# A change to a kernel

A Trainium2 kernel in raw Bass. Each change is traced through the code before it is run; then its result is given, and at the end why.

## The kernel

This version passes the check below. Parts that the changes do not touch are left out, as marked.

~~~python
from contextlib import ExitStack
import concourse.bass as bass
from concourse import mybir
F32 = mybir.dt.float32
I32 = mybir.dt.int32
BF16 = mybir.dt.bfloat16
ALU = mybir.AluOpType
ACT = mybir.ActivationFunctionType
AX = mybir.AxisListType
P = 128
NEG = -9.0e15
EPS = 1e-5
# ... lines 13 to 19 left out
SORTED = 48
TIES = 24
OPEN = 256
def scope(nc, ctx):
    def sb(name, shape, dt=F32):
        return ctx.enter_context(nc.sbuf_tensor(name, shape, dt))
    def ps(name, shape, dt=F32):
        return ctx.enter_context(nc.psum_tensor(name, shape, dt))
    def sem(name):
        return ctx.enter_context(nc.semaphore(name))
# ... lines 30 to 50 left out
def while_over(eng, flag, least, times, body):
# ... lines 52 to 54 left out
    with eng.If(eng.snap(flag) > least):
        with eng.Fori(0, side):
            with eng.If(eng.snap(flag) > least):
                with eng.Fori(0, side):
                    with eng.If(eng.snap(flag) > least):
                        with eng.Fori(0, side):
                            with eng.If(eng.snap(flag) > least):
                                body()
# ... lines 63 to 69 stand in the diff
        self.width = width
        self.scalars = sb("scalars", [P, len(self.NAMES), 2])
# ... lines 72 to 92 left out
    def one(self, name, k):
        return self.scalars[:, self.NAMES.index(name), k:k + 1]
# ... lines 95 to 101 left out
    def sort_tops(self, eng, n_seg):
        def tops(k):
            return self.cand[k][:, 0:n_seg, :].rearrange("p a b -> p (a b)")
# ... lines 105 to 117 left out
        eng.tensor_copy(self.both("whole"), self.both("total"))
    def solve_sorted(self, eng):
        both, one = self.both, self.one
        last, tau = self.sorted[:, :, SORTED - 1], self.sorted[:, :, SORTED]
        tops = [self.sorted[:, k, 0:SORTED] for k in range(2)]
# ... lines 123 to 148 left out
        both, one = self.both, self.one
# ... lines 150 to 157 left out
        step = FIRST_STEP
# ... lines 159 to 244 left out
        eng.tensor_scalar(both("scale"), both(strict), 2.0 ** -24, 1.0 - 2.0 ** -24, ALU.mult, ALU.add)
# ... lines 246 to 252 left out
        def one(name):
            return self.one(name, k)
# ... lines 255 to 274 left out
        step = FIRST_STEP
# ... lines 276 to 319 left out
        eng.tensor_scalar(one("scale"), one("strict"), 2.0 ** -24, 1.0 - 2.0 ** -24, ALU.mult, ALU.add)
# ... lines 321 to 349 left out
        eng.match_replace(out=self.work[:, :], in_to_replace=self.hits[:, 8 * n:8 * n + 8], in_values=src,
                          imm_value=BIG_E)
    def drop_ties(self, eng):
        eng.match_replace(out=self.work[:, ::-1], in_to_replace=self.drops[:, :], in_values=self.work[:, ::-1],
                          imm_value=-1.0)
# ... lines 355 to 358 left out
    def select(self, eng, k, e_pad, kind, flag, regs, both_ways):
        def another():
            self.another_round(eng, k, e_pad[:, 0:self.width])
            spread_flags(eng, [self.round])
            load_flag(eng, self.round, flag, regs)
        def more_ties():
# ... lines 365 to 372 left out
            load_flag(eng, self.round, flag, regs)
        def divide():
            if both_ways:
                self.find_drops(eng, k)
            self.find_ties(eng, k)
            self.mark_ties(eng, 0, e_pad)
# ... lines 379 to 385 stand in the diff
                self.mark_ties(eng, 0, e_pad)
            eng.drain()
            if both_ways:
                self.drop_ties(eng)
            with eng.If(eng.snap(flag) > 1):
# ... lines 391 to 412 left out
def layer0(nc, d, dims, H, ident):
    N, NP, T = dims
    PAIRS = T // 2
    CH = 512
    SEGS = [-(-NP // g) for g in SEG]
    NC = -(-NP // CH)
# ... lines 419 to 424 stand in the diff
        sb, ps, sem = scope(nc, ctx)
        qT = sb("qT", [DA, NP])
        kT = sb("kT", [P, NP])
        XT = sb("XT", [P, NP])
        XR = [sb(f"XR{i}", [P, T, P + 1]) for i in range(3)]
        adj = [sb(f"adj{i}", [P, NP]) for i in range(2)]
        e = [[sb(f"e{b}{k}", [P, NP + 8]) for k in range(2)] for b in range(2)]
# ... lines 432 to 439 stand in the diff
        W3T = sb("W3T", [P, DA])
# ... lines 441 to 450 stand in the diff
        accA = ps("accA", [P, P])
        xz = ps("xz", [P, 4, P])
        xt, zp = xz[:, 0:2, :], xz[:, 2:4, :]
# ... lines 454 to 456 left out
        adj_loaded = [sem(f"l0_adj_loaded{i}") for i in range(2)]
        adj_free = sem("l0_adj_free")
# ... lines 459 to 462 left out
        e_ready = sem("l0_e_ready")
        flags_ready, flagT_ready = sem("l0_flags_ready"), sem("l0_flagT_ready")
# ... lines 465 to 478 stand in the diff
        def seq(step, p, slot):
            return (p + step * PAIRS) * 2 + slot
        def over_pairs(eng, pair, tail=1):
            with eng.Fori(0, (PAIRS - tail) // 2) as pp:
                pair(pp * 2, 0, tail)
# ... lines 484 to 489 stand in the diff
            @block.sync
            def _(eng):
                eng.dma_start(XR[0][:, :, 0:P], d["x_rows"]).then_inc(loaded, 16)
                eng.dma_start(H[:, :, :], d["x_rows"]).then_inc(loaded, 16)
                eng.dma_start(XT[:, :], d["x_t"]).then_inc(loaded, 16)
                eng.dma_start(W1T[:, :], d["W1T"]).then_inc(loaded, 16)
                eng.dma_start(W2T[:, :], d["W2T"]).then_inc(loaded, 16)
# ... lines 497 to 511 stand in the diff
                eng.drain()
                eng.affine_select(out=ident[:, :], in_=ident[:, :], compare_op=ALU.not_equal, fill=1.0,
                                  base=0, pattern=[[-1, P]], channel_multiplier=1)
                eng.drain()
                eng.sem_inc(consts, 1)
                eng.wait_ge(loaded, 16 * N_LOADS)
                for step in range(2):
                    eng.wait_ge(lg_free, 2 + step * STEP_CH + PROJ)
                    def give_q(p, k):
                        eng.wait_ge(qs_free, seq(step, p, k) + 1)
# ... lines 522 to 564 stand in the diff
                eng.sem_inc(qs_free, 2)
                eng.sem_inc(wT_free, 2)
                eng.wait_ge(loaded, 16 * N_LOADS)
# ... lines 568 to 574 stand in the diff
                        eng.wait_ge(lg_free, n + 1)
                        eng.matmul(lg[n % 2][0:DA, 0:rhs.shape[1]], lhsT, rhs, start=True, stop=True)\
                           .then_inc(lg_ready, 1)
                    def logits(p, k):
                        eng.wait_ge(qs_ready, seq(step, p, k) + 1)
                        for c in range(NC):
                            n = chunk(step, p, k, c)
                            bank = chunk(step, 0, k, c) % 2
                            sl = cols(c, N)
                            eng.wait_ge(lg_free, n + 1)
                            eng.matmul(lg[bank][:, 0:sl.stop - sl.start], qs[k][:, :], kT[:, sl],
# ... lines 586 to 611 stand in the diff
                        def turn(c):
                            sl = cols(c)
                            for j in range(sl.start // P, sl.stop // P):
                                o = j * P - sl.start
                                mm = eng.transpose(tr[(k * NC + c) % 2][:, o:o + P],
                                                   e[b][k][:, j * P:(j + 1) * P], ident[:, :])
                            mm.then_inc(tr_ready, 1)
                        turn(0)
                        for c in range(NC):
# ... lines 621 to 623 left out
                            if c == 0:
                                eng.wait_ge(rowA_ready, t + 1)
                            sl = cols(c)
                            for j in range(sl.start // P, sl.stop // P):
                                o = j * P - sl.start
                                mm = eng.matmul(accA[:, :], wT[(k * NC + c) % 2][:, o:o + P], xa[:, j, 0:P],
                                                start=(j == 0), stop=(j == T - 1))
                            if c == NC - 1:
                                mm.then_inc(accA_ready, 1)
                                eng.drain()
                                eng.sem_inc(wT_free, 1)
# ... lines 635 to 667 stand in the diff
                        eng.wait_ge(lg_free, 2 + step * STEP_CH + c + 1)
                        project(1, W2T[:, :], h1[:, cols(c)], c)
                    for c in range(NC):
                        project(2, W3T[:, :], XT[:, cols(c)], c)
                    eng.wait_ge(lg_free, 2 + step * STEP_CH + PROJ)
                    for p in range(2):
                        logits(p, 0)
# ... lines 675 to 686 stand in the diff
                        eng.wait_ge(lg_ready, n + 1)
                        sl = cols(c)
                        eng.activation(dst[:, sl], lg[n % 2][0:DA, 0:sl.stop - sl.start], ACT.Copy)\
                           .then_inc(lg_free, 1)
                    def copy_logits(p, b, k):
                        for c in range(NC):
                            sl = cols(c, N)
                            eng.wait_ge(lg_ready, chunk(step, p, k, c) + 1)
                            eng.activation(e[b][k][:, sl], lg[chunk(step, 0, k, c) % 2][:, 0:sl.stop - sl.start],
                                           ACT.Copy).then_inc(lg_free, 1)
                    def exps(p, b, k):
                        eng.wait_ge(negmax_ready, seq(step, p, k) + 1)
                        eng.activation(e[b][k][:, 0:N], e[b][k][:, 0:N], ACT.Exp, bias=negmax[k],
                                       accum_out=total[k])
                    def exp_tops(p):
                        eng.wait_ge(tops_ready, turn_of(step, p) + 1)
                        for k in range(2):
                            tops = (find.sorted[:, k, :] if step == 0 else
                                    find.cand[k][:, 0:SEGS[1], :].rearrange("p a b -> p (a b)"))
# ... lines 706 to 717 stand in the diff
                            sl = cols(c)
                            n = t * NC + c
                            eng.wait_ge(tr_ready, n + 1)
                            eng.wait_ge(wT_free, n + 1)
                            eng.activation(wT[(k * NC + c) % 2][:, 0:sl.stop - sl.start],
# ... lines 723 to 759 stand in the diff
                            project(which, dst, c)
                    for k in range(2):
                        copy_logits(0, 0, k)
                    for k in range(2):
                        exps(0, 0, k)
# ... lines 765 to 771 stand in the diff
                kinds = [eng.alloc_register(f"tile_flag{k}") for k in range(2)]
# ... lines 773 to 776 left out
                find.set_constants(eng)
# ... lines 778 to 780 left out
                eng.sem_inc(zeroed, 1)
                for step in range(2):
                    def tops(p, b, k):
                        eng.wait_ge(lg_free, 2 + chunk(step, p, k, NC - 1) + 1)
                        eng.memset(gate[:, :], 0.0)
                        segment_tops(eng, e[b][k][:, 0:N], N, find.cand[k], SEG[step])
                        eng.drain()
                        eng.tensor_reduce(rowmax[k], find.cand[k][:, 0:SEGS[step], 0], AX.X, ALU.max)
                        eng.drain()
                        eng.tensor_scalar(negmax[k], rowmax[k], -1.0, None, ALU.mult).then_inc(negmax_ready, 1)
                    def give_tops():
# ... lines 792 to 794 left out
                        eng.sem_inc(tops_ready, 1)
                    def search(p):
                        eng.wait_ge(e_ready, turn_of(step, p) + 1)
                        eng.memset(gate[:, :], 0.0)
                        if step == 0:
                            find.solve_sorted(eng)
                        else:
                            find.solve_halving(eng, SEGS[1])
                        eng.sem_inc(flags_ready, 1)
                    def read_flags(p):
                        eng.wait_ge(flagT_ready, turn_of(step, p) + 1)
                        eng.tensor_reduce(find.flag_int[:, :], flagT[:, :, :], AX.X, ALU.max)
                        eng.drain()
                        for k in range(2):
                            eng.reg_load(kinds[k], find.flag_int[0:1, k:k + 1])
# ... lines 810 to 850 stand in the diff
    eng.tensor_reduce(stat[:, :], x[:, :, :], AX.X, ALU.add)
# ... lines 852 to 860 left out
    eng.tensor_scalar(stat[:, :], stat[:, :], 1.0 / P, EPS, ALU.mult, ALU.add).then_inc(var_ready, 1)
# ... lines 862 to 870 left out
def normalize(nc, d, dims, H):
    N, NP, T = dims
    with ExitStack() as ctx:
        sb, ps, sem = scope(nc, ctx)
# ... lines 875 to 903 left out
def graph_sums(nc, d, dims, H, ident, diag, epm, negs):
    N, NP, T = dims
    HEADS = 3
    BUFS = 4
    with ExitStack() as ctx:
        sb, ps, sem = scope(nc, ctx)
# ... lines 910 to 912 left out
        adj = [sb(f"g_adj{i}", [P, NP]) for i in range(BUFS)]
# ... lines 914 to 917 left out
        WT = sb("gat_WT_s", [P, HEADS, P])
        av = sb("gat_a_s", [P, HEADS, 2])
        V = sb("V", [P, 3, HEADS])
# ... lines 921 to 933 left out
        adj_loaded = [sem(f"g_adj_loaded{i}") for i in range(BUFS)]
        adj_free = sem("g_adj_free")
# ... lines 936 to 943 left out
        NC = -(-T // 4)
# ... lines 945 to 950 left out
        with nc.Block() as block:
            @block.sync
            def _(eng):
                eng.dma_start(WT[:, :, :], d["gat_WT"]).then_inc(loaded, 16)
                eng.dma_start(av[:, :, :], d["gat_a"]).then_inc(loaded, 16)
                def load(r, q):
                    t = r * BUFS + q
                    eng.wait_ge(adj_free, t + 1)
                    eng.dma_start(adj[q][:, :], d["adjT"][bass.ds(t * P, P), :]).then_inc(adj_loaded[q], 16)
# ... lines 960 to 964 left out
            def _(eng):
                eng.sem_inc(adj_free, BUFS)
                eng.sem_inc(mask_free, 2)
                for c in range(NC):
                    if c >= 2:
                        eng.wait_ge(hT_ready, c - 1)
                    for j in range(4 * c, min(4 * c + 4, T)):
                        mm = eng.transpose(tp[c % 2][:, (j % 4) * P:(j % 4 + 1) * P], H[:, j, :], ident[:, :])
                    mm.then_inc(hT_turned, 1)
                eng.wait_ge(loaded, 32)
                for h in range(HEADS):
                    mm = eng.matmul(vp[:, h, :], WT[:, h, :], av[:, h, :], start=True, stop=True)
                mm.then_inc(v_summed, 1)
                eng.wait_ge(hT_ready, NC)
                eng.wait_ge(v_ready, 1)
                for j in range(T):
                    mm = eng.matmul(yp[:, j, :], hT[:, j * P:(j + 1) * P], V[:, :, :].rearrange("p a b -> p (a b)"),
                                    start=True, stop=True)
                mm.then_inc(y_summed, 1)
                eng.wait_ge(y_ready, 1)
                eng.wait_ge(ones_ready, 1)
                def tile(r, q):
# ... lines 987 to 989 left out
                    for j in range(T):
                        mm = eng.matmul(sp[k], H[:, j, :], adj[q][:, j * P:(j + 1) * P],
                                        start=(j == 0), stop=(j == T - 1))
                    mm.then_inc(adj_free, 1)
# ... lines 994 to 1001 left out
                    eng.sem_inc(sums_ready, 1)
                    eng.sem_inc(mask_free, 1)
                over_tiles(eng, tile)
            @block.scalar
            def _(eng):
                eng.sem_inc(sums_copied, 2)
                for c in range(NC):
                    n = min(512, NP - c * 512)
                    eng.wait_ge(hT_turned, c + 1)
                    eng.activation(hT[:, c * 512:c * 512 + n], tp[c % 2][:, 0:n], ACT.Copy).then_inc(hT_ready, 1)
                def copy_sums(r, q):
# ... lines 1013 to 1018 left out
                    eng.sem_inc(sums_copied, 1)
                over_tiles(eng, copy_sums)
            @block.vector
            def _(eng):
                eng.memset(ones[:, :], 1.0).then_inc(ones_ready, 1)
                eng.wait_ge(v_summed, 1)
                for part in range(3):
                    mm = eng.tensor_copy(V[:, part, :], vp[:, :, part % 2])
                mm.then_inc(v_ready, 1)
# ... lines 1028 to 1061 left out
def attention(nc, d, dims, H, ident, epm, negs):
    N, NP, T = dims
    HEADS = 3
    PAIRS = T // 2
    NC = -(-NP // 512)
    PER_PAIR = 2 * HEADS * NC
    BANKS = 6
    RING = 6
    LEAD = BANKS - 1
    order = [(k, h) for k in range(2) for h in range(HEADS)]
    with ExitStack() as ctx:
        sb, ps, sem = scope(nc, ctx)
        EB = sb("EB", [P, 2 * HEADS, NP])
        adj = [sb(f"a_adj{i}", [P, NP]) for i in range(2)]
        adjT = sb("a_adjT", [P, NP])
# ... lines 1077 to 1079 left out
        W = sb("gat_W_s", [P, HEADS, P])
# ... lines 1081 to 1083 left out
        negmax = [sb(f"a_negmax{i}", [P, 1]) for i in range(HEADS)]
        den = [sb(f"a_den{i}", [P, 1]) for i in range(HEADS)]
        inv = [sb(f"a_inv{i}", [P, 1]) for i in range(HEADS)]
        rows = sb("a_rows", [P, P])
# ... lines 1088 to 1096 left out
        adj_loaded = [sem(f"a_adj_loaded{i}") for i in range(2)]
# ... lines 1098 to 1102 left out
        inv_ready = sem("a_inv_ready")
# ... lines 1104 to 1118 left out
        def seq(p, n):
            return p * 2 * HEADS + n
        def chunk(p, g):
            return p * PER_PAIR + g
        def over_pairs(eng, pair):
            pair(0, True, False)
            with eng.Fori(1, PAIRS - 1) as p:
                pair(p, False, False)
            pair(PAIRS - 1, False, True)
# ... lines 1128 to 1194 left out
                def turn_rows(p, n):
                    q = seq(p, n)
                    eng.wait_ge(rows_ready, q + 1)
                    if order[n][1] == 0:
                        eng.wait_ge(sup_copied, p * 2 + order[n][0])
                    eng.wait_ge(rowsT_ready, q)
                    eng.transpose(rt, rows[:, :], ident[:, :]).then_inc(rt_ready, 1)
# ... lines 1202 to 1211 left out
                def pair(p, first, last):
                    for g in range(PER_PAIR):
                        n, c = g // NC, g % NC
                        if g + LEAD < PER_PAIR or not last:
                            turn(p, g + LEAD, first and g + LEAD < PER_PAIR, c == 0 and not (first and g == 0))
                        before = None if first and n == 0 else (p, n - 1) if n else (p - 1, len(order) - 1)
                        if before is not None and c == 3:
                            turn_rows(*before)
                        if before is not None and c == NC - 1:
                            project(*before)
                        eng.wait_ge(pT_ready, chunk(p, g) + 1)
                        if c == 0 and before is not None:
                            eng.wait_ge(rows_ready, seq(p, n))
                        for j in blocks(c):
                            mm = eng.matmul(acc[:, :], pT[g % RING][:, (j % 4) * P:(j % 4 + 1) * P],
                                            H[:, j, :], start=(j == 0), stop=(j == T - 1))
                        mm.then_inc(acc_ready if c == NC - 1 else pT_free, 1)
# ... lines 1229 to 1249 left out
                def copy_rows(p, n):
                    eng.wait_ge(acc_ready, seq(p, n) + 1)
                    eng.wait_ge(inv_ready, seq(p, n) + 1)
                    eng.activation(rows[:, :], acc[:, :], ACT.Copy, scale=inv[order[n][1]][:, :])\
                       .then_inc(rows_ready, 1)
# ... lines 1255 to 1267 left out
                def pair(p, first, last):
                    for n in range(len(order)):
                        before = None if first and n == 0 else (p, n - 1) if n else (p - 1, len(order) - 1)
                        if before is not None:
                            copy_rows(*before)
                        if n + 2 < len(order) or not last:
                            exp(p, n + 2)
                        if before is not None:
                            copy_turned(*before)
# ... lines 1277 to 1347 left out
                def pair(p, first, last):
                    for n in range(len(order)):
                        if n + 2 < len(order) or not last:
                            logits(p, n + 2, first and n == 0)
                        inverse(p, n)
                        weigh(p, n, first)
# ... lines 1354 to 1356 left out
def gates_and_output(nc, d, dims, H, ident, diag):
    N, NP, T = dims
    PAIRS = T // 2
    G = 4
    with ExitStack() as ctx:
        sb, ps, sem = scope(nc, ctx)
# ... lines 1363 to 1397 left out
        with nc.Block() as block:
# ... lines 1399 to 1430 left out
            def _(eng):
                eng.wait_ge(loaded, 16 * 12)
                eng.wait_ge(ones_ready, 1)
                def sums(p, b):
# ... lines 1435 to 1438 left out
                    RZ, NN = slice(0, 2 * P), slice(2 * P, 3 * P)
# ... lines 1440 to 1508 left out
def program(nc, d, dims):
    N, NP, T = dims
    with ExitStack() as ctx:
        sb, ps, sem = scope(nc, ctx)
        H = sb("H", [P, T, P])
        ident = sb("ident", [P, P])
# ... lines 1515 to 1522 left out
def kernel(x, adj, L0_gnn_W1, L0_gnn_W2, L0_gnn_W3, L0_gnn_U1, L0_gnn_U2, L0_gnn_ln_g, L0_gnn_ln_b,
# ... lines 1524 to 1529 left out
    N, D = x.shape
    T = -(-N // P)
    T += T % 2
    NP = T * P
    rows = np.concatenate([x] + [x[-1:]] * (NP - N), axis=0)
# ... lines 1535 to 1561 left out
~~~

## The check

Each version is built for the chip and then run in the instruction-level simulator with its race detector on. The run must end, and the outputs must be finite and agree with the reference within bounds. A version can fail by a data race, a semaphore race, a deadlock, NaN or inf, wrong values, a read of memory that it has not written, or a refusal by the build. The simulator fills memory that was never written with NaN and refuses most reads of bytes that still belong to an earlier tile.

## Change 1, to the kernel above

~~~diff
--- before.py
+++ after.py
@@ -63,7 +63,7 @@
 class Search:
     NAMES = ("total", "whole", "theta", "value", "tau", "lo", "cut", "cut_eff", "cut_kept", "above", "best", "left",
              "over", "up", "known", "reaches", "covers", "partial", "short", "strict", "backward", "cut_dropped", "scale", "levels", "shut", "mass_hi", "rowmax",
-             "negmax", "inv_sum", "inv_kept0", "inv_kept1", "kept",
+             "negmax", "inv_kept0", "inv_kept1", "kept",
              "r_above0", "r_theta", "r_below", "r_was", "r_stays", "r_moves", "r_tau", "r_hi", "r_value", "r_bound",
              "r_above", "r_known", "r_up", "r_mass")
     def __init__(self, sb, width):
@@ -379,7 +379,9 @@
             eng.reg_mov(flag, kind)
             with eng.If(eng.snap(kind) > OPEN - 1):
                 eng.drain()
-                another()
+                with eng.Fori(0, 2):
+                    with eng.If(eng.snap(flag) > OPEN - 1):
+                        another()
                 while_over(eng, flag, OPEN - 1, self.width // 8, another)
                 eng.drain()
                 self.find_ties(eng, k)
@@ -419,6 +421,8 @@
     DA = d["W2T"].shape[0]
     PROJ = 3 * NC
     STEP_CH = PROJ + T * NC
+    UNITS = 2 * PAIRS
+    TURN = PAIRS // 2
     def cols(c, end=NP):
         return slice(c * CH, min((c + 1) * CH, end))
     with ExitStack() as ctx:
@@ -432,8 +436,8 @@
         wT = [sb(f"wT{i}", [P, CH]) for i in range(2)]
         find = Search(sb, NP)
         h1 = find.work[0:DA, 0:NP]
-        rowmax, negmax, inv_sum, total, kept = (
-            [find.one(n, k) for k in range(2)] for n in ("rowmax", "negmax", "inv_sum", "total", "kept"))
+        rowmax, negmax, total, kept = (
+            [find.one(n, k) for k in range(2)] for n in ("rowmax", "negmax", "total", "kept"))
         inv_kept = [[find.one(f"inv_kept{b}", k) for k in range(2)] for b in range(2)]
         W1T = sb("W1T", [P, DA])
         W2T = sb("W2T", [DA, DA])
@@ -441,10 +445,11 @@
         UT = sb("UT", [P, 2, 2, P])
         qs = [sb(f"qs{i}", [P, P]) for i in range(2)]
         gate = sb("gate", [P, 1])
-        rawR = [sb(f"rawR{i}", [P, P + 1]) for i in range(2)]
-        rowR = [sb(f"rowR{i}", [P, P]) for i in range(2)]
-        rowA = [sb(f"rowA{i}", [P, P]) for i in range(2)]
-        xTR, xTA, zs = sb("xTR", [P, 2, P]), sb("xTA", [P, 2, P]), sb("zs", [P, 2, P])
+        inv_sums = sb("inv_sums", [P, T])
+        rawR = [[sb(f"rawR{s}{k}", [P, P + 1]) for k in range(2)] for s in range(2)]
+        rowA = [sb(f"rowA{k}", [P, P]) for k in range(2)]
+        xT = sb("xT", [P, 2, P])
+        zsR, zsA = sb("zsR", [P, 2, P]), sb("zsA", [P, 2, P])
         lg = [ps(f"lg{i}", [P, CH]) for i in range(2)]
         tr = [ps(f"tr{i}", [P, CH]) for i in range(2)]
         accR = ps("accR", [P, P + 1])
@@ -465,14 +470,16 @@
         w_ready = sem("l0_w_ready")
         tr_ready = sem("l0_tr_ready")
         wT_ready, wT_free = sem("l0_wT_ready"), sem("l0_wT_free")
-        accR_ready, rawR_ready = sem("l0_accR_ready"), sem("l0_rawR_ready")
-        sum_ready, inv_ready = sem("l0_sum_ready"), sem("l0_inv_ready")
-        rowR_ready = sem("l0_rowR_ready")
-        xtR_ready, xTR_ready = sem("l0_xtR_ready"), sem("l0_xTR_ready")
         accA_ready, rowA_ready = sem("l0_accA_ready"), sem("l0_rowA_ready")
         xtA_ready, xTA_ready = sem("l0_xtA_ready"), sem("l0_xTA_ready")
-        z_ready, zs_ready = sem("l0_z_ready"), sem("l0_zs_ready")
-        added = sem("l0_added")
+        zA_ready, zsA_ready = sem("l0_zA_ready"), sem("l0_zsA_ready")
+        addedA = sem("l0_addedA")
+        accR_ready, accR_read = sem("l0_accR_ready"), sem("l0_accR_read")
+        inv_ready, rowR_ready = sem("l0_inv_ready"), sem("l0_rowR_ready")
+        hop_done = sem("l0_hop_done")
+        xtR_ready, xTR_ready = sem("l0_xtR_ready"), sem("l0_xTR_ready")
+        zR_ready, zsR_ready = sem("l0_zR_ready"), sem("l0_zsR_ready")
+        addedR = sem("l0_addedR")
         N_LOADS = 8
         def turn_of(step, p):
             return p + step * PAIRS
@@ -484,6 +491,24 @@
                 pair(pp * 2 + 1, 1, tail)
             for p in range((PAIRS - tail) // 2 * 2, PAIRS):
                 pair(p, p % 2, PAIRS - 1 - p)
+        def units_of(p, hop):
+            if hop == 0:
+                return [(p * 2 + 1, 1), (p * 2 + 2, 0)]
+            if hop == 1:
+                return [(p * 2, 0), (p * 2 + 1, 1)]
+            return [(PAIRS, 1)]
+        def over_pairs_with_rows(eng, pair):
+            with eng.Fori(0, TURN // 2) as pp:
+                pair(pp * 2, 0, 3, 0)
+                pair(pp * 2 + 1, 1, 3, 0)
+            pair(TURN, TURN % 2, 3, 2)
+            with eng.Fori(0, (PAIRS - TURN - 3) // 2) as pp:
+                pair(pp * 2 + TURN + 1, (TURN + 1) % 2, 3, 1)
+                pair(pp * 2 + TURN + 2, TURN % 2, 3, 1)
+            for p in range(TURN + 1 + (PAIRS - TURN - 3) // 2 * 2, PAIRS):
+                pair(p, p % 2, PAIRS - 1 - p, 1)
+        def hop_of(hop):
+            return 0 if hop == 0 else 1
         def chunk(step, p, slot, c):
             return step * STEP_CH + PROJ + (p * 2 + slot) * NC + c
         with nc.Block() as block:
@@ -497,15 +522,15 @@
                 eng.dma_start(W3T[:, :], d["W3T"]).then_inc(loaded, 16)
                 eng.dma_start(UT[:, 0, :, :], d["U1T"]).then_inc(loaded, 16)
                 eng.dma_start(UT[:, 1, :, :], d["U2T"]).then_inc(loaded, 16)
-                for step in range(2):
-                    with eng.Fori(0, PAIRS) as p:
+                for hop in range(2):
+                    with eng.Fori(0, PAIRS) as q:
                         for k in range(2):
-                            eng.wait_ge(adj_free, seq(step, p, k) + 1)
-                            eng.dma_start(adj[k][:, :], d["adjT"][bass.ds((p * 2 + k) * P, P), :]).then_inc(adj_loaded[k], 16)
-                eng.wait_ge(added, 2 * PAIRS + 1)
+                            eng.wait_ge(adj_free, seq(hop, q, k) + 1)
+                            eng.dma_start(adj[k][:, :], d["adjT"][bass.ds((q * 2 + k) * P, P), :]).then_inc(adj_loaded[k], 16)
+                eng.wait_ge(addedA, 2 * PAIRS)
+                eng.wait_ge(addedR, UNITS)
             @block.gpsimd
             def _(eng):
-                eng.sem_inc(added, 1)
                 eng.memset(ident[:, :], 0.0)
                 for k in range(3):
                     eng.memset(XR[k][:, :, P:P + 1], 1.0)
@@ -522,43 +547,57 @@
                         eng.tensor_copy(qs[k][0:DA, :], qT[:, bass.ds((p * 2 + k) * P, P)])
                         eng.drain()
                         eng.sem_inc(qs_ready, 1)
-                    def add_self(p, k):
-                        src = XR[0] if step == 0 else XR[2]
-                        eng.wait_ge(rawR_ready, seq(step, p, k) + 2)
-                        eng.tensor_tensor(rawR[k][:, :], rawR[k][:, :], src[:, bass.ds(p * 2 + k, 1), :]
-                                          .rearrange("p a n -> p (a n)"), ALU.add)
-                        eng.drain()
-                        eng.sem_inc(sum_ready, 1)
-                    def give_rows(p, k):
-                        eng.wait_ge(inv_ready, seq(step, p, k) + 1)
-                        eng.tensor_tensor(rowR[k][:, :], rawR[k][:, 0:P], inv_sum[k].to_broadcast([P, P]), ALU.mult)
-                        eng.drain()
-                        eng.sem_inc(rowR_ready, 1)
-                        if step == 0:
-                            eng.tensor_copy(XR[2][:, bass.ds(p * 2 + k, 1), 0:P], rowR[k][:, :].unsqueeze(1))
                     def give_attended(p):
                         if step == 0:
                             eng.wait_ge(xTA_ready, turn_of(step, p) + 1)
                             for k in range(2):
                                 eng.tensor_copy(XR[1][:, bass.ds(p * 2 + k, 1), 0:P], rowA[k][:, :].unsqueeze(1))
-                            eng.tensor_copy(XT[:, bass.ds(p * 2 * P, 2 * P)], xTA[:, :, :].rearrange("p a n -> p (a n)"))
-                        eng.wait_ge(zs_ready, turn_of(step, p) + 2)
-                        eng.tensor_tensor(H[:, bass.ds(p * 2, 2), :], H[:, bass.ds(p * 2, 2), :], zs[:, :, :], ALU.add)
-                        eng.drain()
-                        eng.sem_inc(added, 1)
+                            eng.tensor_copy(XT[:, bass.ds(p * 2 * P, 2 * P)], xT[:, :, :].rearrange("p a n -> p (a n)"))
+                        eng.wait_ge(zsA_ready, turn_of(step, p) + 1)
+                        eng.tensor_tensor(H[:, bass.ds(p * 2, 2), :], H[:, bass.ds(p * 2, 2), :], zsA[:, :, :], ALU.add)
+                        eng.drain()
+                        eng.sem_inc(addedA, 1)
+                    def scale_rows(u, s):
+                        eng.wait_ge(inv_ready, u + 1)
+                        for k in range(2):
+                            eng.tensor_tensor(rawR[s][k][:, 0:P], rawR[s][k][:, 0:P],
+                                              inv_sums[:, bass.ds(u * 2 + k, 1)].to_broadcast([P, P]), ALU.mult)
+                        eng.drain()
+                        eng.sem_inc(rowR_ready, 2)
+                        for k in range(2):
+                            eng.tensor_copy(XR[2][:, bass.ds(u * 2 + k, 1), 0:P], rawR[s][k][:, 0:P].unsqueeze(1))
+                        eng.drain()
+                        eng.sem_inc(hop_done, 1)
+                    def add_rows(u, hop):
+                        q = u - hop * PAIRS
+                        eng.wait_ge(zsR_ready, u + 1)
+                        eng.tensor_tensor(H[:, bass.ds(q * 2, 2), :], H[:, bass.ds(q * 2, 2), :], zsR[:, :, :], ALU.add)
+                        eng.drain()
+                        eng.sem_inc(addedR, 1)
                     def pair(p, b, rest):
-                        add_self(p, 0)
-                        add_self(p, 1)
                         if rest >= 2:
                             give_q(p + 2, 0)
                             give_q(p + 2, 1)
-                        give_rows(p, 0)
-                        give_rows(p, 1)
+                        give_attended(p)
+                    def pair_with_rows(p, b, rest, hop):
+                        if rest >= 2:
+                            give_q(p + 2, 0)
+                            give_q(p + 2, 1)
+                        if hop == 0:
+                            for u, s in units_of(p, hop):
+                                scale_rows(u, s)
+                        for u, s in units_of(p, hop):
+                            add_rows(u, hop_of(hop))
                         give_attended(p)
                     for p in range(2):
                         give_q(p, 0)
                         give_q(p, 1)
-                    over_pairs(eng, pair, tail=3)
+                    if step == 0:
+                        over_pairs(eng, pair, tail=3)
+                    else:
+                        scale_rows(0, 0)
+                        add_rows(0, 0)
+                        over_pairs_with_rows(eng, pair_with_rows)
             @block.tensor
             def _(eng):
                 eng.sem_inc(adj_free, 2)
@@ -568,7 +607,6 @@
                 eng.wait_ge(consts, 1)
                 eng.wait_ge(zeroed, 1)
                 for step in range(2):
-                    xf = XR[0] if step == 0 else XR[2]
                     xa = XR[0] if step == 0 else XR[1]
                     def project(which, lhsT, rhs, c):
                         n = step * STEP_CH + which * NC + c
@@ -586,26 +624,35 @@
                                        start=True, stop=True).then_inc(lg_ready, 1)
                         eng.drain()
                         eng.sem_inc(qs_free, 1)
-                    def rows(p, k):
-                        eng.wait_ge(adj_loaded[k], (p + step * PAIRS + 1) * 16)
-                        eng.wait_ge(rawR_ready, seq(step, p, k) + 1)
-                        for j in range(T):
-                            mm = eng.matmul(accR[:, :], adj[k][:, j * P:(j + 1) * P], xf[:, j, :],
-                                            start=(j == 0), stop=(j == T - 1))
-                        mm.then_inc(accR_ready, 1)
-                        eng.drain()
-                        eng.sem_inc(adj_free, 1)
+                    def rows(u, hop):
+                        xf = XR[0] if hop == 0 else XR[2]
+                        for k in range(2):
+                            eng.wait_ge(adj_loaded[k], (u + 1) * 16)
+                            eng.wait_ge(accR_read, u * 2 + k + 1)
+                            eng.matmul(accR[:, :], ident[:, :],
+                                       xf[:, bass.ds((u - hop * PAIRS) * 2 + k, 1), :].rearrange("p a n -> p (a n)"),
+                                       start=True, stop=False)
+                            for j in range(T):
+                                mm = eng.matmul(accR[:, :], adj[k][:, j * P:(j + 1) * P], xf[:, j, :],
+                                                start=False, stop=(j == T - 1))
+                            mm.then_inc(accR_ready, 1)
+                            eng.drain()
+                            eng.sem_inc(adj_free, 1)
+                    def turn_rows(u, s):
+                        eng.wait_ge(rowR_ready, u * 2 + 2)
+                        for k in range(2):
+                            mm = eng.transpose(xt[:, k, :], rawR[s][k][:, 0:P], ident[:, :])
+                        mm.then_inc(xtR_ready, 1)
+                    def update_rows(u, hop):
+                        eng.wait_ge(xTR_ready, u + 1)
+                        for k in range(2):
+                            mm = eng.matmul(zp[:, k, :], xT[:, k, :], UT[:, 0, hop, :], start=True, stop=True)
+                        mm.then_inc(zR_ready, 1)
                     def turn_flags(p):
                         eng.wait_ge(flags_ready, turn_of(step, p) + 1)
                         for k in range(2):
                             mm = eng.transpose(flagT[:, k, :], find.flags[:, k:k + 1], ident[:, :])
                         mm.then_inc(flagT_ready, 1)
-                    def turn_rows(p):
-                        eng.wait_ge(rowR_ready, seq(step, p, 1) + 1)
-                        eng.wait_ge(zs_ready, turn_of(step, p) + 1)
-                        for k in range(2):
-                            mm = eng.transpose(xt[:, k, :], rowR[k][:, :], ident[:, :])
-                        mm.then_inc(xtR_ready, 1)
                     def attend(p, b, k):
                         t = seq(step, p, k)
                         eng.wait_ge(w_ready, t + 1)
@@ -635,33 +682,48 @@
                             else:
                                 mm.then_inc(wT_free, 1)
                     def turn_attended(p):
-                        eng.wait_ge(xTR_ready, turn_of(step, p) + 1)
                         eng.wait_ge(rowA_ready, seq(step, p, 1) + 2)
                         for k in range(2):
                             mm = eng.transpose(xt[:, k, :], rowA[k][:, :], ident[:, :])
                         mm.then_inc(xtA_ready, 1)
                     def update(p):
                         eng.wait_ge(xTA_ready, turn_of(step, p) + 1)
+                        eng.wait_ge(zsA_ready, turn_of(step, p))
                         for k in range(2):
-                            eng.matmul(zp[:, k, :], xTR[:, k, :], UT[:, 0, step, :], start=True, stop=False)
-                            mm = eng.matmul(zp[:, k, :], xTA[:, k, :], UT[:, 1, step, :], start=False, stop=True)
-                        mm.then_inc(z_ready, 1)
+                            mm = eng.matmul(zp[:, k, :], xT[:, k, :], UT[:, 1, step, :], start=True, stop=True)
+                        mm.then_inc(zA_ready, 1)
                     def pair(p, b, rest):
-                        rows(p, 0)
-                        rows(p, 1)
-                        if step == 1:
-                            turn_flags(p)
                         attend(p, b, 0)
-                        if step == 0 and rest:
+                        if rest:
                             turn_flags(p + 1)
-                        turn_rows(p)
                         attend(p, b, 1)
                         if rest >= 2:
                             logits(p + 2, 0)
                             logits(p + 2, 1)
                         turn_attended(p)
                         update(p)
-                    eng.wait_ge(added, step * PAIRS + 1)
+                    def pair_with_rows(p, b, rest, hop):
+                        units = units_of(p, hop)
+                        if hop == 2:
+                            eng.wait_ge(hop_done, PAIRS)
+                        for u, s in units:
+                            rows(u, hop_of(hop))
+                        turn_flags(p)
+                        attend(p, b, 0)
+                        turn_rows(*units[0])
+                        attend(p, b, 1)
+                        if rest >= 2:
+                            logits(p + 2, 0)
+                            logits(p + 2, 1)
+                        update_rows(units[0][0], hop_of(hop))
+                        for u, s in units[1:]:
+                            turn_rows(u, s)
+                            eng.wait_ge(zsR_ready, u)
+                            update_rows(u, hop_of(hop))
+                        turn_attended(p)
+                        eng.wait_ge(zsR_ready, units[-1][0] + 1)
+                        update(p)
+                    eng.wait_ge(addedA, step * PAIRS)
                     for c in range(NC):
                         project(0, W1T[:, :], XT[:, cols(c)], c)
                     for c in range(NC):
@@ -675,12 +737,18 @@
                         logits(p, 1)
                     if step == 0:
                         turn_flags(0)
-                    over_pairs(eng, pair, tail=3)
+                        over_pairs(eng, pair, tail=3)
+                    else:
+                        rows(0, 0)
+                        turn_rows(0, 0)
+                        update_rows(0, 0)
+                        eng.wait_ge(zsR_ready, 1)
+                        over_pairs_with_rows(eng, pair_with_rows)
             @block.scalar
             def _(eng):
                 eng.sem_inc(lg_free, 2)
-                for copied in (rawR_ready, zs_ready, rowA_ready):
-                    eng.sem_inc(copied, 1)
+                eng.sem_inc(rowA_ready, 1)
+                eng.sem_inc(accR_read, 1)
                 for step in range(2):
                     def project(which, dst, c):
                         n = step * STEP_CH + which * NC + c
@@ -706,12 +774,25 @@
                             eng.activation(tops, tops, ACT.Exp, bias=negmax[k])
                         eng.drain()
                         eng.sem_inc(e_ready, 1)
-                    def copy_rows(p, k):
-                        eng.wait_ge(accR_ready, seq(step, p, k) + 1)
-                        eng.activation(rawR[k][:, :], accR[:, :], ACT.Copy).then_inc(rawR_ready, 1)
-                    def copy_turned_rows(p):
-                        eng.wait_ge(xtR_ready, turn_of(step, p) + 1)
-                        eng.activation(xTR[:, :, :], xt, ACT.Copy).then_inc(xTR_ready, 1)
+                    def copy_rows(u, s, hop):
+                        for k in range(2):
+                            eng.wait_ge(accR_ready, u * 2 + k + 1)
+                            if hop == 0:
+                                eng.activation(rawR[s][k][:, :], accR[:, :], ACT.Copy).then_inc(accR_read, 1)
+                            else:
+                                eng.activation(rawR[s][k][:, 0:P], accR[:, 0:P], ACT.Copy,
+                                               scale=inv_sums[:, bass.ds((u - PAIRS) * 2 + k, 1)])\
+                                   .then_inc(accR_read, 1)
+                        if hop:
+                            eng.drain()
+                            eng.sem_inc(rowR_ready, 2)
+                    def copy_turned_rows(u):
+                        eng.wait_ge(xtR_ready, u + 1)
+                        eng.activation(xT[:, :, :], xt, ACT.Copy).then_inc(xTR_ready, 1)
+                    def copy_update_rows(u):
+                        eng.wait_ge(zR_ready, u + 1)
+                        eng.wait_ge(addedR, u)
+                        eng.activation(zsR[:, :, :], zp, ACT.Copy).then_inc(zsR_ready, 1)
                     def copy_attended(p, b, k):
                         t = seq(step, p, k)
                         for c in range(NC):
@@ -723,37 +804,48 @@
                                            tr[(k * NC + c) % 2][:, 0:sl.stop - sl.start],
                                            ACT.Copy).then_inc(wT_ready, 1)
                         if k == 0:
-                            eng.wait_ge(added, turn_of(step, p) + 1)
+                            eng.wait_ge(addedA, turn_of(step, p))
                         eng.wait_ge(accA_ready, t + 1)
                         eng.activation(rowA[k][:, :], accA[:, :], ACT.Copy, scale=inv_kept[b][k])\
                            .then_inc(rowA_ready, 1)
+                    def copy_turned_attended(p):
+                        eng.wait_ge(xtA_ready, turn_of(step, p) + 1)
+                        eng.activation(xT[:, :, :], xt, ACT.Copy).then_inc(xTA_ready, 1)
                     def copy_update(p):
-                        eng.wait_ge(xtA_ready, turn_of(step, p) + 1)
-                        eng.activation(xTA[:, :, :], xt, ACT.Copy).then_inc(xTA_ready, 1)
-                        eng.wait_ge(z_ready, turn_of(step, p) + 1)
-                        eng.activation(zs[:, :, :], zp, ACT.Copy).then_inc(zs_ready, 1)
+                        eng.wait_ge(zA_ready, turn_of(step, p) + 1)
+                        eng.activation(zsA[:, :, :], zp, ACT.Copy).then_inc(zsA_ready, 1)
                     def pair(p, b, rest):
-                        if step == 0:
-                            if rest:
-                                exps(p + 1, 1 - b, 0)
-                            copy_rows(p, 0)
-                            if rest:
-                                exps(p + 1, 1 - b, 1)
-                                exp_tops(p + 1)
-                            copy_rows(p, 1)
-                        else:
-                            copy_rows(p, 0)
-                            copy_rows(p, 1)
-                            if rest:
-                                exps(p + 1, 1 - b, 0)
-                                exps(p + 1, 1 - b, 1)
-                                exp_tops(p + 1)
+                        if rest:
+                            exps(p + 1, 1 - b, 0)
                         copy_attended(p, b, 0)
-                        copy_turned_rows(p)
+                        if rest:
+                            exps(p + 1, 1 - b, 1)
+                            exp_tops(p + 1)
                         copy_attended(p, b, 1)
                         if rest >= 2:
                             copy_logits(p + 2, b, 0)
                             copy_logits(p + 2, b, 1)
+                        copy_turned_attended(p)
+                        copy_update(p)
+                    def pair_with_rows(p, b, rest, hop):
+                        units = units_of(p, hop)
+                        for u, s in units:
+                            copy_rows(u, s, hop_of(hop))
+                        if rest:
+                            exps(p + 1, 1 - b, 0)
+                            exps(p + 1, 1 - b, 1)
+                            exp_tops(p + 1)
+                        copy_attended(p, b, 0)
+                        copy_turned_rows(units[0][0])
+                        copy_attended(p, b, 1)
+                        if rest >= 2:
+                            copy_logits(p + 2, b, 0)
+                            copy_logits(p + 2, b, 1)
+                        copy_update_rows(units[0][0])
+                        for u, s in units[1:]:
+                            copy_turned_rows(u)
+                            copy_update_rows(u)
+                        copy_turned_attended(p)
                         copy_update(p)
                     for which, dst in enumerate((h1, qT, kT[0:DA, :])):
                         for c in range(NC):
@@ -765,7 +857,13 @@
                     exp_tops(0)
                     for k in range(2):
                         copy_logits(1, 1, k)
-                    over_pairs(eng, pair, tail=3)
+                    if step == 0:
+                        over_pairs(eng, pair, tail=3)
+                    else:
+                        copy_rows(0, 0, 0)
+                        copy_turned_rows(0)
+                        copy_update_rows(0)
+                        over_pairs_with_rows(eng, pair_with_rows)
             @block.vector
             def _(eng):
                 flag = eng.alloc_register("round_flag")
@@ -810,41 +908,41 @@
                     def select(p, b, k):
                         find.select(eng, k, e[b][k][:, :], kinds[k], flag, regs, step == 1)
                         eng.reciprocal(inv_kept[b][k], kept[k]).then_inc(w_ready, 1)
-                    def invert_sums(p):
+                    def invert_sums(u, s):
                         for k in range(2):
-                            eng.wait_ge(sum_ready, seq(step, p, k) + 1)
-                            eng.reciprocal(inv_sum[k], rawR[k][:, P:P + 1]).then_inc(inv_ready, 1)
-                    if step == 0:
-                        def whole(p, b, before):
-                            tops(p, b, 0)
-                            tops(p, b, 1)
+                            eng.wait_ge(accR_read, u * 2 + k + 2)
+                            inv = eng.reciprocal(inv_sums[:, bass.ds(u * 2 + k, 1)], rawR[s][k][:, P:P + 1])
+                        inv.then_inc(inv_ready, 1)
+                    def pair(p, b, rest):
+                        search(p)
+                        if rest:
+                            tops(p + 1, 1 - b, 0)
+                        read_flags(p)
+                        select(p, b, 0)
+                        select(p, b, 1)
+                        if rest:
+                            tops(p + 1, 1 - b, 1)
                             give_tops()
-                            if before is not None:
-                                invert_sums(before)
-                            search(p)
-                            read_flags(p)
-                            select(p, b, 0)
-                            select(p, b, 1)
-                        whole(0, 0, None)
-                        with eng.Fori(0, (PAIRS - 1) // 2) as pp:
-                            whole(pp * 2 + 1, 1, pp * 2)
-                            whole(pp * 2 + 2, 0, pp * 2 + 1)
-                        invert_sums(PAIRS - 1)
-                        continue
-                    def pair(p, b, rest):
+                    def pair_with_rows(p, b, rest, hop):
                         search(p)
                         if rest:
                             tops(p + 1, 1 - b, 0)
                             tops(p + 1, 1 - b, 1)
                             give_tops()
                         read_flags(p)
+                        if hop == 0:
+                            for u, s in units_of(p, hop):
+                                invert_sums(u, s)
                         select(p, b, 0)
-                        invert_sums(p)
                         select(p, b, 1)
                     tops(0, 0, 0)
                     tops(0, 0, 1)
                     give_tops()
-                    over_pairs(eng, pair)
+                    if step == 0:
+                        over_pairs(eng, pair)
+                    else:
+                        invert_sums(0, 0)
+                        over_pairs_with_rows(eng, pair_with_rows)
 def layernorm_rows(eng, x, sq, stat, rstd, std_ready, var_ready, turn, T):
     def spread(v):
         return v[:, :].unsqueeze(2).to_broadcast([P, T, P])
~~~

### Trace

1. Hunks in order.
 - `NAMES`: drops `inv_sum`.
 - `select`: two guarded `another()` calls before `while_over`.
 - Constants `UNITS = 2 * PAIRS`, `TURN = PAIRS // 2`.
 - SBUF: `inv_sums [P, T]`, `rawR[s][k]`, one `xT`, `zsR`/`zsA`; `rowR`, `xTR`, `xTA`, `zs` go.
 - Semaphores: separate A and R families, `accR_read`, `hop_done`.
 - Helpers: `units_of`, `over_pairs_with_rows`, `hop_of`.
 - sync: loads run by hop; the end waits on `addedA` and `addedR`.
 - gpsimd: `scale_rows`, `add_rows`, `pair_with_rows`.
 - tensor: self row added by an `ident` matmul; `turn_rows`, `update_rows`; step 0 has no rows work.
 - scalar: `copy_rows`, `copy_turned_rows`, `copy_update_rows`, `copy_turned_attended`.
 - vector: step 0 interleaves `tops(p + 1)`; `invert_sums(u, s)`.

2. `another()` twice. Each call is guarded by `eng.snap(flag) > OPEN - 1`, and the flag is set by `reg_mov(flag, kind)` and reloaded in `another`. `while_over` tests the flag again. These are extra rounds of the same kind; nothing new is touched.

3. Space. `rowR` (1024 B) leaves, two more `rawR` (1032 B) arrive, the three 1024 B tiles stay three, and `inv_sums` adds 4T B. Growth is about 0.1 KiB, so no sum is needed.

4. Schedule over pairs. The printed hop formulas need PAIRS odd: prologue unit 0, then 2p+1 and 2p+2 for p < TURN, giving units 0..2·TURN = PAIRS-1. Does the loop visit every p? `eng.Fori(0, TURN // 2)` covers pairs 0..2·(TURN//2)-1, then `pair(TURN, ...)`. With PAIRS = 13, TURN = 6: 0..5, 6, then 7..10, then 11, 12. Complete. With PAIRS = 11, TURN = 5: 0..3, then 5; pair 4 would be missed and `hop_done` would stop at 9 of 11. N is not printed, so this stays open; the rest assumes TURN even.

5. Step 0, A path. `turn_attended(p)` waits `rowA_ready >= seq(p,1)+2`. ScalarE issues that copy after `copy_update(p-1)`, and its queue is strict FIFO, so zp has been read. `update(p)` waits `xTA_ready >= p+1`, so xt has been read. `zsA` and `rowA` are rewritten only after `wait_ge(addedA, turn_of(step, p))`, which follows the gpsimd reads and a drain. The removed `added` initial increment is matched by thresholds one lower.

6. Step 0, vector. `tops(p+1, 1-b, 0)` now precedes `select(p)`, overwriting `cand[0]` and `negmax[0]` and letting ScalarE overwrite `total[0]`. Does `select` need them? The old step 1 already ran both `tops(p+1)` before `select`, through the same routine. `give_tops`, which touches `sorted`, stays after both selects. The wait chain is sound: PE `turn_flags(p+1)` needs `search(p+1)`, which needs `exps(p+1,1)`, which needs only vector's `tops(p+1,1)` and ScalarE's passage through `copy_attended(p,0)`.

7. accR. `accR_read` starts at 1; rows(0,k=0) waits 1, k=1 waits 2, u=1 waits 3 and 4. `copy_rows` waits `accR_ready` 1, 2, 3. `invert_sums` waits u·2+k+2. The counts agree. The ident matmul has start=True and the rest start=False, so the self row and its 1.0 in column P are added once.

8. adj. `adj_free` starts at 2; load (0,1,0) waits 3, given after rows(0, k=0) and a drain. One load per `adj_loaded[k]` is in flight. `xf` in hop 1 is `XR[2]`; PE waits `hop_done >= PAIRS` in hop 2 first, after all 0..PAIRS-1 copies. `inv_sums` reaches ScalarE in hop 1 through inv_ready, hop_done and accR_ready.

9. rawR reuse. `scale_rows` does `sem_inc(rowR_ready, 2)` and only then `tensor_copy(XR[2]..., rawR[s][k])`. Is that read ordered before ScalarE's next write of the slot? Middle trip: units 2p+1, 2p+2 are written after `copy_update_rows(2p)`, which waited `addedR >= 2p`. gpsimd reaches `add_rows(2p-1)` only after `scale_rows(2p)` and its drain, so both slots are free.

10. First trip of the same question. Unit 0 uses slot 0; pair 0 writes unit 1 (slot 1), then unit 2 (slot 0). Before that ScalarE has waited `xtR_ready >= 1`, `zR_ready >= 1`, `addedR >= 0` (no wait at all), and `accR_ready` up to 5. PE behind those waited `rowR_ready >= 2`, `xTR_ready`, `zsR_ready >= 1`, `accR_read`, `adj_loaded`. None follows gpsimd's copies, which come after the rowR_ready increment; `addedR >= 1` is first awaited later, in `copy_update_rows(1)`. So gpsimd's read of `rawR[0][k]` and ScalarE's write of unit 2 are unordered. The time margin is large, since two units of T matmuls lie between, but no semaphore gives the order.

11. The xz bank. `xz = ps("xz", [P, 4, P])` is 4·128·4 = 2048 B, one PSUM bank holding both xt and zp. Old `turn_rows` waited `zs_ready` before writing xt. New hop 0, pair 0, tensor: `update_rows(1)` writes zp and increments zR_ready to 2; then `turn_rows(2, 0)` waits only `rowR_ready >= 6`. gpsimd runs `scale_rows(1)` and `scale_rows(2)` before any add, so 6 can be reached during the attend work. The transpose then writes xt at once. `eng.wait_ge(zsR_ready, u)` stands after `turn_rows`.

12. Meanwhile ScalarE, released by zR_ready = 2, runs `copy_update_rows(1)`, reading zp in the same bank and partitions. Nothing orders the transpose against that read. The Trainium skill's PSUM page says that a TensorE write and a ScalarE read of one bank and quadrant collide even at disjoint columns.

13. Does the tail of the pair have the same gap? After `update_rows(units[-1])`, `turn_attended(p)` waits `rowA_ready >= seq(1,p,1)+2`. ScalarE gave that before `copy_update_rows(units[0][0])`, so it is already met; xt is written while zp may be read. `wait_ge(zsR_ready, units[-1][0] + 1)` comes only after `turn_attended`. This repeats in every step 1 pair, hops 1 and 2 included.

14. The first `turn_rows(units[0])` of a pair is closed: rowR_ready there descends, in hop 0 through `accR_read` and in hops 1 and 2 directly, from ScalarE's `copy_rows`, which follows `copy_update(p-1)`. The prologue is closed by its ending `wait_ge(zsR_ready, 1)`.

15. Semaphore ownership. rowR_ready is raised by gpsimd in hop 0 and by ScalarE in hop 1; the second series begins behind hop_done, so the waits are not ambiguous.

16. Weighing. The bank conflict of steps 11 to 13 has its wait one call too late and should overlap on ordinary timing in pair 0 of step 1. The rawR gap of step 10 is another unordered pair, with a wide margin in time. A skipped pair would need an odd TURN and would show only later as a hang. The forecast is a data race, most likely on the xz bank.

Verdict before the run: it fails with a data race (chance of passing: 17 in 100).

### Result

The version failed with a data race.

~~~text
RaceCondition: Single-core race (core 0)
WRITE(rawR00) without proper synchronization with prior op READ(rawR00) which is Pool instruction #100, but this WRITE is only synchronized with Pool instructions through #99.
Prior Instruction I-341 :  PL TensorCopy out=[dt.float32@XR2_set:[[3354, 128], [1, 128]]] in=[dt.float32@rawR00_set:[[129, 128], [1, 128]]] 
Current Instruction I-5521 : ACT Activation wait:S[l0_accR_ready]>=R[Activation_tmp_5518] out=[dt.float32@rawR00_set:[[129, 128], [1, 129]]] in=[dt.float32@accR_set:[[129, 128], [1, 129]], 0, 1, 0] func=ActivationFunctionType.Copy  update:S[l0_accR_read]++1
~~~

## Trying a fix

Step 10's pair: `rawR00` is `rawR[0][0]`; Pool #100 is I-341, the `XR[2]` copy; I-5521 is ScalarE's `copy_rows` write, synchronized through #99. `rowR_ready` must follow those copies. Steps 11 to 13's late `zsR_ready` waits also need moving ahead of the transposes.

~~~diff
--- before.py
+++ after.py
@@ -564,8 +564,8 @@
                                               inv_sums[:, bass.ds(u * 2 + k, 1)].to_broadcast([P, P]), ALU.mult)
                         eng.drain()
-                        eng.sem_inc(rowR_ready, 2)
                         for k in range(2):
                             eng.tensor_copy(XR[2][:, bass.ds(u * 2 + k, 1), 0:P], rawR[s][k][:, 0:P].unsqueeze(1))
                         eng.drain()
+                        eng.sem_inc(rowR_ready, 2)
                         eng.sem_inc(hop_done, 1)
                     def add_rows(u, hop):
@@ -718,9 +718,9 @@
                         update_rows(units[0][0], hop_of(hop))
                         for u, s in units[1:]:
+                            eng.wait_ge(zsR_ready, u)
                             turn_rows(u, s)
-                            eng.wait_ge(zsR_ready, u)
                             update_rows(u, hop_of(hop))
+                        eng.wait_ge(zsR_ready, units[-1][0] + 1)
                         turn_attended(p)
-                        eng.wait_ge(zsR_ready, units[-1][0] + 1)
                         update(p)
                     eng.wait_ge(addedA, step * PAIRS)
~~~

The drained copies now precede `rowR_ready`, and PE's `xtR_ready` carries that order to ScalarE. The moved waits let ScalarE finish reading `zp` before `xt` is written; its copies need no later PE work, so no cycle arises. Counts and space stay. The message's 3354 / 129 gives T = 26, PAIRS = 13, TURN = 6, so no pair is skipped. Left-out search lines beside the earlier `tops(p + 1)` remain the main risk. Chance of passing: 82 in 100.

The patched version passed the check.

The pass confirms the `rowR_ready` order; the patched version was not run on a chip. It is a cure. It gives up the overlap of the `XR[2]` copies with `turn_rows` in hop 0. "`rowR_ready` must follow those copies" is too strong: a wait on `hop_done` in `copy_rows` would order them too. No run tested the two moved `zsR_ready` waits alone. The try's remark on left-out lines concerned risk only.

## Why change 1 failed

An increment does not vouch for what its engine does after it. Before the change `give_rows` also copied into `XR[2]` after raising `rowR_ready`, but it read `rowR[k]`, which Pool alone wrote; scaling in place made ScalarE the next writer of the buffer being read.

The code lacks the order on a chip too, where the Trainium skill's overview calls unsynchronised access to the same memory a real hazard. `XR[2]` could take unit 2's raw rows, though the time margin is wide (not run).

The trace in hindsight. The forecast of a data race was right, and step 10 decided it. Step 16, "most likely on the xz bank", is false: the race reported was on `rawR[0][0]`, and unit 2's `copy_rows` comes before that bank's conflict. Step 10, "two units of T matmuls lie between": before `rawR[0][0]` is rewritten there are three groups of T + 1, 81 matmuls, one and a half units. Step 11, "before any add": `add_rows(0, 0)` already ran; `add_rows(1, ...)` and `add_rows(2, ...)` are later. PAIRS = 13 and TURN = 6 settle step 4's doubt. Step 6 leaned on left-out lines. The xz fault of steps 11 to 13 was never reported by a run; the patched version moves both `zsR_ready` waits ahead of the transposes.

To carry over. When a producer signals a buffer as ready and then reads it once more itself, check that the next writer of that slot is ordered after the later read, directly or through a chain of waits, and test the first trip separately, where a threshold such as `addedR >= u` is zero.
